# A change to a kernel

A Trainium2 kernel in Tile for eight cores. Each change is traced through the code before it is run; then its result is given, and at the end why.

## The inputs

From the reference program:

~~~python
kernel_name = 'mk_cond_seq_d2_seqx_r4_7568c9'
~~~

The reference program's inputs, by name, type and shape, before any split over the cores:

~~~text
x: bfloat16 [128, 64, 256]
cond_1024: bfloat16 [128, 256]
L0_cond_mat_qkv_w: bfloat16 [768, 256]
L0_cond_q_bias: bfloat16 [256]
L0_cond_v_bias: bfloat16 [256]
L0_cond_scale_mul: bfloat16 [1, 16, 1, 1]
L0_cond_proj_w: bfloat16 [256, 256]
L0_cond_proj_b: bfloat16 [256]
L0_cond_ada_w: bfloat16 [1536, 256]
L0_cond_ada_b: bfloat16 [1536]
L0_cond_fc1_w: bfloat16 [1024, 256]
L0_cond_fc1_b: bfloat16 [1024]
L0_cond_fc2_w: bfloat16 [256, 1024]
L0_cond_fc2_b: bfloat16 [256]
L1_cond_norm_g: bfloat16 [256]
L1_cond_norm_b: bfloat16 [256]
L1_cond_Wq: bfloat16 [256, 256]
L1_cond_bq: bfloat16 [256]
L1_cond_Wk: bfloat16 [256, 256]
L1_cond_bk: bfloat16 [256]
L1_cond_Wv: bfloat16 [256, 256]
L1_cond_bv: bfloat16 [256]
L1_cond_emb_W: bfloat16 [256, 512]
L1_cond_emb_b: bfloat16 [512]
L1_cond_sn_g: bfloat16 [256]
L1_cond_sn_b: bfloat16 [256]
L1_cond_out_W: bfloat16 [256, 256]
L1_cond_out_b: bfloat16 [256]
~~~

## The kernel

This version passes the check below.

~~~python
import math
from contextlib import ExitStack, nullcontext
import concourse.bass as bass
import concourse.tile as tile
from concourse import mybir
from concourse.libnrt import PhysicalAddress, get_dma_mask_from_physical, logical_to_physical_core_id
BF = mybir.dt.bfloat16
F32 = mybir.dt.float32
AF = mybir.ActivationFunctionType
OP = mybir.AluOpType
AX = mybir.AxisListType
ET = mybir.EngineType
NT = 8
NCH = 4
LAG = 2
TPC = 2
CT = 256
def input_shard_spec():
    ax = ("core_a", "core_b", "hbm")
    return {"x": (ax, None, None), "cond_1024": (ax, None)}
def kernel(tc, ins, outs):
    nc = tc.nc
    out = outs[0]
    V, S, G, PE = nc.vector, nc.scalar, nc.gpsimd, nc.tensor
    groups = [list(range(8))]
    with ExitStack() as es:
        cst = es.enter_context(tc.tile_pool(name="cst", bufs=1))
        wk = es.enter_context(tc.tile_pool(name="wk", bufs=3))
        ps_a = es.enter_context(tc.tile_pool(name="ps_a", bufs=7, space=bass.MemoryType.PSUM))
        ps_b = es.enter_context(tc.tile_pool(name="ps_b", bufs=1, space=bass.MemoryType.PSUM))
        dr = es.enter_context(tc.tile_pool(name="dr", bufs=1, space=bass.MemoryType.DRAM))
        def C(shape, dt, name):
            return cst.tile(shape, dt, name=name)
        def W(shape, dt, name, tag=None, bufs=None):
            return wk.tile(shape, dt, name=name, tag=tag or name, **({"bufs": bufs} if bufs else {}))
        def PA(shape, dt, name):
            return ps_a.tile(shape, dt, name=name, tag="A")
        def PB(shape, dt, name):
            return ps_b.tile(shape, dt, name=name, tag="B")
        S.preload_act_table_set("natural_log_exp_and_others")
        startup = tc.manual_schedule(engines={ET.PE, ET.DVE, ET.Activation, ET.Pool})
        startup.__enter__()
        ident = C([128, 128], BF, "ident")
        G.memset(ident[:], 0.0)
        G.affine_select(out=ident[:], in_=ident[:], compare_op=OP.not_equal, fill=1.0, base=0,
                        pattern=[[-1, 128]], channel_multiplier=1)
        nhalf = C([128, NT], F32, "nhalf")
        G.memset(nhalf[:], -0.5)
        ones = C([128, 256], BF, "ones")
        V.memset(ones[:], 0.0)
        V.memset(ones[0:1, :], 1.0)
        x_sb = C([128, NT, 256], BF, "x_sb")
        xv = ins["x"][:, :, :].rearrange("s l c -> (s l) c").rearrange("(t p) c -> p t c", p=128)
        cond_sb = C([16, 256], BF, "cond_sb")
        adaT = C([128, 2, 1536], BF, "adaT")
        qkvT = C([128, 2, 768], BF, "qkvT")
        projT = C([128, 2, 256], BF, "projT")
        fc1T = C([128, 2, 1024], BF, "fc1T")
        fc2T = C([128, 8, 256], BF, "fc2T")
        ada_w = ins["L0_cond_ada_w"]
        def row(name, n, eng):
            t = C([1, n], BF, "r_" + name)
            eng.dma_start(out=t[:], in_=ins[name][:].unsqueeze(0))
            return t
        nc.scalar.dma_start(out=cond_sb[:], in_=ins["cond_1024"][:, :])
        nc.sync.dma_start(out=x_sb[:, 0:2], in_=xv[:, 0:2])
        nc.sync.dma_start_transpose(out=adaT[:, :, 512:1280], in_=ada_w[512:1280, :])
        nc.sync.dma_start_transpose(out=qkvT[:], in_=ins["L0_cond_mat_qkv_w"][:, :])
        adab = row("L0_cond_ada_b", 1536, nc.scalar)
        qb = row("L0_cond_q_bias", 256, nc.scalar)
        smr = C([1, 16], BF, "smr")
        nc.scalar.dma_start(out=smr[:], in_=ins["L0_cond_scale_mul"][:, :, :, :].rearrange("a h b c -> a (h b c)"))
        nc.sync.dma_start(out=x_sb[:, 2:8], in_=xv[:, 2:8])
        nc.sync.dma_start_transpose(out=adaT[:, :, 0:512], in_=ada_w[0:512, :])
        vbias = row("L0_cond_v_bias", 256, nc.scalar)
        projb = row("L0_cond_proj_b", 256, nc.scalar)
        nc.sync.dma_start_transpose(out=projT[:], in_=ins["L0_cond_proj_w"][:, :])
        nc.sync.dma_start_transpose(out=adaT[:, :, 1280:1536], in_=ada_w[1280:1536, :])
        nc.sync.dma_start_transpose(out=fc1T[:], in_=ins["L0_cond_fc1_w"][:, :])
        nc.sync.dma_start_transpose(out=fc2T[:], in_=ins["L0_cond_fc2_w"][:, :])
        wz = C([128, 512], BF, "wz")
        V.memset(wz[:], 0.0)
        gblk = C([128, 8], BF, "gblk")
        V.tensor_reduce(out=gblk[:], in_=ident[:].rearrange("p (a b) -> p a b", b=16), axis=AX.X, op=OP.max)
        onehot = C([128, 4, 64], BF, "onehot")
        V.tensor_copy(onehot[:], ident[:, :4].unsqueeze(2).to_broadcast([128, 4, 64]))
        gsum = C([128, 32], BF, "gsum")
        G.memset(gsum[:], 0.0)
        G.tensor_copy(gsum[:, 0:8], gblk[:])
        e16 = C([1, 128], BF, "e16")
        G.memset(e16[:], 0.0)
        selg = C([128, 4, 8], BF, "selg")
        G.tensor_copy(selg[:], ident[:].rearrange("p (j a) -> p j a", a=32)[:, :, 0:8])
        expd = C([128, 4, 128], BF, "expd")
        G.tensor_copy(expd[:].rearrange("p j (a b) -> p j a b", b=16),
                      selg[:].unsqueeze(3).to_broadcast([128, 4, 8, 16]))
        def layer_norm(src, eps, act=False):
            st = W([128, TPC, 6], F32, "st")
            mv = W([128, TPC, 2], F32, "mv")
            for t in range(TPC):
                V.bn_stats(st[:, t], src[:, t])
            for t in range(TPC):
                V.bn_aggr(mv[:, t], st[:, t])
            rs = W([128, TPC], F32, "rs")
            ve = W([128, TPC], F32, "ve")
            V.tensor_scalar(ve[:], mv[:, :, 1], eps, None, OP.add)
            G.tensor_tensor(rs[:], ve[:], nhalf[:, :TPC], OP.pow)
            xh = W([128, TPC, 256], BF, "xh")
            if act:
                nb = W([128, TPC], F32, "nb")
                V.scalar_tensor_tensor(nb[:], mv[:, :, 0], -1.0, rs[:], OP.mult, OP.mult)
                for t in range(TPC):
                    S.activation(xh[:, t], src[:, t], AF.Identity, scale=rs[:, t:t + 1], bias=nb[:, t:t + 1])
                return xh
            for t in range(TPC):
                V.tensor_scalar(xh[:, t], src[:, t], mv[:, t, 0:1], rs[:, t:t + 1], OP.subtract, OP.mult)
            return xh
        w = PB([128, 512], F32, "warm")
        for _ in range(8):
            PE.matmul(w[:], lhsT=ident[:], rhs=wz[:], start=True, stop=True)
        ctp = PA([128, 2, 16], BF, "ctp")
        for k in range(2):
            PE.transpose(ctp[:, k], cond_sb[:, 128 * k:128 * k + 128], ident[:16, :16])
        ex = C([128, 32], F32, "ex")
        S.activation(ex[:], ctp[:].rearrange("p a b -> p (a b)"), AF.Exp, scale=-1.0)
        xh0 = layer_norm(x_sb[:, 0:2], 1e-6)
        V.tensor_scalar(ex[:], ex[:], 1.0, None, OP.add)
        V.reciprocal(ex[:], ex[:])
        scT = C([128, 2, 16], BF, "scT")
        V.tensor_tensor(scT[:].rearrange("p a b -> p (a b)"), ex[:], ctp[:].rearrange("p a b -> p (a b)"), OP.mult)
        smp = PB([128, 1], F32, "smp")
        for j in range(2):
            G.tensor_copy(e16[:, 32 * j:32 * j + 8], smr[:, 8 * j:8 * j + 8])
        PE.matmul(smp[:], lhsT=e16[:], rhs=ones[0:1, 0:1], start=True, stop=True)
        lsc = C([128, 1], F32, "lsc")
        V.tensor_scalar(lsc[:], smp[:], float(math.log(100.0)), 10.0 * math.log(2.0), OP.min, OP.add)
        def ada_pair(i):
            adp = PB([128, 4, 16], F32, "adp")
            for blk in range(4):
                col = (512, 1024)[blk // 2] + 256 * i + 128 * (blk % 2)
                for k in range(2):
                    PE.matmul(adp[:, blk], lhsT=adaT[:, k, col:col + 128], rhs=scT[:, k], start=(k == 0), stop=False)
                PE.matmul(adp[:, blk], lhsT=adab[:, col:col + 128], rhs=ones[0:1, :16], start=False, stop=True)
            sc = C([128, 2, 16], BF, f"sc{i}")
            V.tensor_scalar(sc[:], adp[:, 0:2], 1.0, None, OP.add)
            sh = C([128, 2, 16], BF, f"sh{i}")
            V.tensor_copy(sh[:], adp[:, 2:4])
            return sc, sh
        state0 = {}
        def dense(src, name, tag):
            t = cst.tile([128, 2, 16, 64], BF, name=name, tag=tag)
            for c in range(NCH):
                state0["dense"] = G.tensor_copy(t[:, :, 4 * c:4 * c + 4], src[:, :, 4 * c:4 * c + 4].unsqueeze(3).to_broadcast([128, 2, 4, 64]))
            return t[:].rearrange("p k s l -> p k (s l)")
        sc1, sh1 = ada_pair(0)
        P_ = {"S1": dense(sc1[:], "S1", "D0"), "sc1": sc1, "sh1": sh1}
        P_["H1"] = dense(sh1[:], "H1", "D2")
        def columns(rowt, n, name, dt=F32):
            p = PB([128, n], F32, "colp")
            for k in range(n):
                PE.matmul(p[:, k:k + 1], lhsT=rowt[:, 128 * k:128 * k + 128], rhs=ones[0:1, 0:1], start=True, stop=True)
            t = C([128, n], dt, name)
            state0["columns"] = V.tensor_copy(t[:], p[:])
            return t
        qbc = columns(qb, 2, "qbc")
        start_end = state0["columns"]
        pool_end = state0["dense"]
        startup.__exit__(None, None, None)
        brow = C([128, 5, 256], BF, "brow")
        with tc.issue_after(pool_end.ins):
            G.memset(brow[:], 0.0)
        def gammas():
            gmp = PB([16, 512], F32, "gmp")
            for k in range(2):
                PE.matmul(gmp[:], lhsT=scT[:, k], rhs=adaT[:, k, 0:512], start=(k == 0), stop=False)
            PE.matmul(gmp[:], lhsT=ones[0:1, :16], rhs=adab[:, 0:512], start=False, stop=True)
            gms = C([16, 512], BF, "gms")
            S.activation(gms[:], gmp[:], AF.Copy)
            gmd = dr.tile([16, 512], BF, name="gmd")
            nc.sync.dma_start(out=gmd[:], in_=gms[:])
            Gam = C([128, NT, 512], BF, "Gam")
            gv = gmd[:].rearrange("(t two) c -> two t c", two=2)
            for h in range(2):
                nc.sync.dma_start(out=Gam[64 * h:64 * h + 64], in_=gv[h:h + 1].broadcast_to([64, NT, 512]))
            return Gam
        def transposed(xh):
            tp = PA([128, 2, 256], BF, "tp")
            for t in range(TPC):
                for k in range(2):
                    PE.transpose(tp[:, k, 128 * t:128 * t + 128], xh[:, t, 128 * k:128 * k + 128], ident[:])
            return tp
        def tok(c):
            return slice(CT * c, CT * c + CT)
        x1 = C([128, NT, 256], BF, "x1")
        x2 = C([128, NT, 256], BF, "x2")
        y_out = x1
        state = {"last_exp0": None, "last_gelu": None, "exps": 0, "gelus": 0}
        def after_gelu():
            return tc.issue_after(state["last_gelu"].ins) if state["last_gelu"] is not None else nullcontext()
        Vas = []
        for i in range(NCH):
            va = C([128, TPC, 16, 17], BF, f"va{i}")
            G.memset(va[:, :, :, 16:17], 1.0)
            Vas.append(va)
        def attn(c, safe):
            cs = slice(2 * c, 2 * c + 2)
            if c == 0 and not safe:
                xh = xh0
            else:
                with (nullcontext() if safe else tc.issue_after(start_end.ins)):
                    xh = layer_norm(x_sb[:, cs], 1e-6)
            yield
            tp = transposed(xh)
            xm = W([128, 2, CT], BF, "xm")
            V.tensor_tensor(xm[:], tp[:], P_["S1"][:, :, tok(c)], OP.mult)
            V.tensor_tensor(xm[:], xm[:], P_["H1"][:, :, tok(c)], OP.add)
            yield
            raw = W([128, 2, 2, CT], BF, "raw", bufs=3)
            sq = W([128, 2, 2, CT], BF, "sq", bufs=2)
            for i in range(2):
                p = PA([128, 2, CT], F32, "qkp")
                for m in range(2):
                    col = 256 * i + 128 * m
                    for k in range(2):
                        PE.matmul(p[:, m], lhsT=qkvT[:, k, col:col + 128], rhs=xm[:, k], start=(k == 0), stop=(k == 1))
                if i == 0:
                    for m in range(2):
                        S.activation(raw[:, i, m], p[:, m], AF.Identity, bias=qbc[:, m:m + 1])
                        S.activation(sq[:, i, m], p[:, m], AF.Square, bias=qbc[:, m:m + 1])
                else:
                    S.activation(raw[:, i], p[:], AF.Copy)
                    S.activation(sq[:, i], p[:], AF.Square)
            vp = PA([128, TPC, 256], F32, "vp")
            for t in range(TPC):
                for k in range(2):
                    PE.matmul(vp[:, t], lhsT=xm[:, k, 128 * t:128 * t + 128], rhs=qkvT[:, k, 512:768], start=(k == 0), stop=(k == 1))
            va = Vas[c]
            S.activation(va[:, :, :, 0:16], vp[:].rearrange("p t (h d) -> p t h d", d=16), AF.Copy)
            yield
            ssp = PA([128, CT], F32, "ssp")
            for j in range(4):
                PE.matmul(ssp[32 * j:32 * j + 32], lhsT=gsum[:], rhs=sq[:, j // 2, j % 2], start=True, stop=True, tile_position=(0, 32 * j))
            ssm = W([128, CT], F32, "ssm")
            V.tensor_scalar(ssm[:], ssp[:], 1e-24, None, OP.max)
            S.activation(ssm[:], ssm[:], AF.Ln, scale=float(2 ** 20))
            rT = W([128, CT], BF, "rT")
            S.activation(rT[:], ssm[:], AF.Exp, scale=-0.5, bias=lsc[:])
            yield
            nrm = W([128, 2, 2, CT], BF, "nrm", bufs=3)
            for i in range(2):
                rp = PA([128, 2, CT], F32, "rp")
                for m in range(2):
                    PE.matmul(rp[:, m], lhsT=expd[:, 2 * i + m], rhs=rT[:], start=True, stop=True)
                V.tensor_tensor(nrm[:, i], raw[:, i], rp[:], OP.mult)
            odd = W([128, 2, 2, CT], BF, "odd", bufs=3)
            state["odd"] = nc.sync.dma_start(out=odd[0:112], in_=nrm[16:128])
            if c == 0 and not safe:
                P_["Gam"] = gammas()
                proj_bias()
                ffn_params()
                l1_params()
            srcs = (nrm, odd)
            yield
            nm4 = None
            if safe:
                mxr = W([128, TPC, 4, 32], BF, "mxr", bufs=1)
                V.memset(mxr[:], 0.0)
                mx = W([128, 4, TPC, 4], BF, "mx", bufs=1)
                spq = [PA([128, 512], F32, "spq") for _ in range(4)]
                for par in range(2):
                    for m in range(2):
                        for t in range(TPC):
                            for s in range(2):
                                for g in range(4):
                                    o = (t * 4 + m * 2 + par) * 64
                                    a, b = 32 * g, 32 * g + 16
                                    tk = slice(128 * t + 64 * s, 128 * t + 64 * s + 64)
                                    PE.matmul(spq[g][64 * s:64 * s + 64, o:o + 64], lhsT=srcs[par][a:b, 0, m, tk],
                                              rhs=srcs[par][a:b, 1, m, tk], start=True, stop=True, tile_position=(a, 64 * s))
                for g in range(4):
                    V.tensor_reduce(out=mx[:, g], in_=spq[g][:].rearrange("p (t j k) -> p t j k", t=2, k=64),
                                    axis=AX.X, op=OP.max)
                for rg in range(4):
                    for t in range(TPC):
                        V.tensor_copy(mxr[:, t, rg, 0:16].rearrange("p (g j) -> p g j", j=4), mx[:, :, t])
                mtp = PA([128, CT], BF, "mtp")
                for t in range(TPC):
                    PE.transpose(mtp[:, 128 * t:128 * t + 128], mxr[:, t].rearrange("p a b -> p (a b)"), ident[:])
                nm4 = W([128, CT], BF, "nm4", bufs=1)
                V.tensor_scalar(nm4[:], mtp[:], -1.0, None, OP.mult)
            P = W([128, 4, TPC, 4, 64], BF, "P", tag="big", bufs=3)
            sp = [PA([128, 512], F32, "sp") for _ in range(4)]
            for par in range(2):
                for m in range(2):
                    for t in range(TPC):
                        for s in range(2):
                            for g in range(4):
                                j = m * 2 + par
                                o = (t * 4 + j) * 64
                                a, b = 32 * g, 32 * g + 16
                                tk = slice(128 * t + 64 * s, 128 * t + 64 * s + 64)
                                PE.matmul(sp[g][64 * s:64 * s + 64, o:o + 64], lhsT=srcs[par][a:b, 1, m, tk], rhs=srcs[par][a:b, 0, m, tk],
                                          start=True, stop=not safe, tile_position=(a, 64 * s))
                                if safe:
                                    PE.matmul(sp[g][64 * s:64 * s + 64, o:o + 64], lhsT=P_["sel"][a:b, 4 * g + j], rhs=nm4[a:b, tk],
                                              start=False, stop=True, tile_position=(a, 64 * s))
            for g in range(4):
                e = S.activation(P[:, g].rearrange("p t j q -> p (t j q)"), sp[g][:], AF.Exp)
            state["last_exp0"] = e
            state["exps"] += 1
            yield
            rec = W([128, TPC, 16], F32, "rec")
            on = W([128, TPC, 16, 16], BF, "on")
            for t in range(TPC):
                o_ = PA([128, 16, 17], F32, "op")
                for h in range(16):
                    m, g, par = h // 8, (h % 8) // 2, h % 2
                    for s in range(2):
                        PE.matmul(o_[64 * s:64 * s + 64, h], lhsT=P[64 * s:64 * s + 64, g, t, m * 2 + par], rhs=va[64 * s:64 * s + 64, t, h],
                                  start=True, stop=True, tile_position=(64 * s, 64 * s))
                V.reciprocal(rec[:, t], o_[:, :, 16])
                V.tensor_tensor(on[:, t], o_[:, :, 0:16], rec[:, t].unsqueeze(2).to_broadcast([128, 16, 16]), OP.mult)
            yield
            tp2 = transposed(on[:].rearrange("p t h d -> p t (h d)"))
            oT = W([128, 2, CT], BF, "oT")
            S.activation(oT[:], tp2[:], AF.Copy)
            yield
            pp = PA([128, TPC, 256], F32, "pp")
            for t in range(TPC):
                for k in range(2):
                    PE.matmul(pp[:, t], lhsT=oT[:, k, 128 * t:128 * t + 128], rhs=projT[:, k], start=(k == 0), stop=False)
                PE.matmul(pp[:, t], lhsT=ones[:, :128], rhs=brow[:, 0], start=False, stop=True)
            tt = W([128, TPC, 256], BF, "tt")
            V.tensor_tensor(tt[:], pp[:], P_["Gam"][:, cs, 0:256], OP.mult)
            V.tensor_tensor(x1[:, cs], tt[:], x_sb[:, cs], OP.add)
            yield
        def proj_bias():
            vbc = columns(vbias, 2, "vbc", BF)
            pbp = PB([1, 256], F32, "pbp")
            for k in range(2):
                PE.matmul(pbp[:], lhsT=vbc[:, k:k + 1], rhs=projT[:, k], start=(k == 0), stop=False)
            PE.matmul(pbp[:], lhsT=ones[0:1, 0:1], rhs=projb[:], start=False, stop=True)
            V.tensor_copy(brow[0:1, 0], pbp[:])
        def ffn_params():
            fc1b = row("L0_cond_fc1_b", 1024, nc.sync)
            nc.sync.dma_start(out=brow[0:1, 1], in_=ins["L0_cond_fc2_b"][:].unsqueeze(0))
            sc2, sh2 = ada_pair(1)
            P_["S2"] = dense(sc2[:], "S2", "D1")
            P_["H2"] = dense(sh2[:], "H2", "D3")
            P_.update(sc2=sc2, sh2=sh2, f1c=columns(fc1b, 8, "f1c"))
        def ffn(c):
            cs = slice(2 * c, 2 * c + 2)
            xh = layer_norm(x1[:, cs], 1e-6)
            yield
            tp = transposed(xh)
            xm = W([128, 2, CT], BF, "xm")
            V.tensor_tensor(xm[:], tp[:], P_["S2"][:, :, tok(c)], OP.mult)
            V.tensor_tensor(xm[:], xm[:], P_["H2"][:, :, tok(c)], OP.add)
            yield "exps"
            hT = W([128, 8, CT], BF, "hT", tag="big", bufs=3)
            for q in range(4):
                hp = PA([128, 2, CT], F32, "hp")
                for fi in range(2):
                    f = 2 * q + fi
                    for k in range(2):
                        PE.matmul(hp[:, fi], lhsT=fc1T[:, k, 128 * f:128 * f + 128], rhs=xm[:, k], start=(k == 0), stop=(k == 1))
                with (tc.issue_after(state["last_exp0"].ins) if state["last_exp0"] is not None else nullcontext()):
                    for fi in range(2):
                        f = 2 * q + fi
                        state["last_gelu"] = S.activation(hT[:, f], hp[:, fi], AF.Gelu, bias=P_["f1c"][:, f:f + 1])
                if q % 2:
                    yield
            state["gelus"] += 1
            fp = PA([128, TPC, 256], F32, "fp")
            for t in range(TPC):
                for f in range(8):
                    PE.matmul(fp[:, t], lhsT=hT[:, f, 128 * t:128 * t + 128], rhs=fc2T[:, f], start=(f == 0), stop=False)
                PE.matmul(fp[:, t], lhsT=ones[:, :128], rhs=brow[:, 1], start=False, stop=True)
            tt = W([128, TPC, 256], BF, "tt")
            V.tensor_tensor(tt[:], fp[:], P_["Gam"][:, cs, 256:512], OP.mult)
            V.tensor_tensor(x2[:, cs], tt[:], x1[:, cs], OP.add)
            yield
        def l1_params():
            quiet = tc.issue_after(pool_end.ins)
            quiet.__enter__()
            W1 = C([128, 2, 768], BF, "W1")
            later = tc.issue_after(state["odd"].ins)
            later.__enter__()
            for i, n in enumerate(("L1_cond_Wq", "L1_cond_Wk", "L1_cond_Wv")):
                nc.sync.dma_start(out=W1[:, :, 256 * i:256 * i + 256], in_=ins[n][:, :].rearrange("(k p) o -> p k o", p=128))
            vb_col = C([4, 256], BF, "vb_col")
            for i, n in enumerate(("L1_cond_norm_g", "L1_cond_norm_b", "L1_cond_sn_g", "L1_cond_sn_b")):
                nc.sync.dma_start(out=vb_col[i:i + 1, :], in_=ins[n][:].unsqueeze(0))
            bq = row("L1_cond_bq", 256, nc.sync)
            bv = row("L1_cond_bv", 256, nc.sync)
            embW = C([128, 2, 512], BF, "embW")
            nc.sync.dma_start(out=embW[:], in_=ins["L1_cond_emb_W"][:, :].rearrange("(k p) o -> p k o", p=128))
            embb = row("L1_cond_emb_b", 512, nc.sync)
            outW = C([128, 2, 256], BF, "outW")
            nc.sync.dma_start(out=outW[:], in_=ins["L1_cond_out_W"][:, :].rearrange("(k p) o -> p k o", p=128))
            nc.sync.dma_start(out=brow[0:1, 4], in_=ins["L1_cond_out_b"][:].unsqueeze(0))
            Gt = C([128, NT, 256], BF, "Gt")
            cv = ins["cond_1024"][:, :].rearrange("(t two) c -> two t c", two=2)
            for h in range(2):
                nc.sync.dma_start(out=Gt[64 * h:64 * h + 64], in_=cv[h:h + 1].broadcast_to([64, NT, 256]))
            later.__exit__(None, None, None)
            vcp = PB([128, 2, 4], BF, "vcp")
            for k in range(2):
                PE.transpose(vcp[:, k], vb_col[:, 128 * k:128 * k + 128], ident[:4, :4])
            vc = C([128, 2, 4], F32, "vc")
            V.tensor_copy(vc[:], vcp[:])
            nb_bf = C([128, 2], BF, "nb_bf")
            V.tensor_copy(nb_bf[:], vcp[:, :, 1])
            W1g = C([128, 2, 768], BF, "W1g")
            for k in range(2):
                G.tensor_tensor(W1g[:, k], W1[:, k], vc[:, k, 0:1].to_broadcast([128, 768]), OP.mult)
            hsum = C([128, 2, 16], F32, "hsum")
            wqv = W1g[:, :, 0:256].rearrange("p k (h d) -> p k h d", d=16)
            V.tensor_reduce(out=hsum[:], in_=wqv, axis=AX.X, op=OP.add)
            V.tensor_scalar(hsum[:], hsum[:], 1.0 / 16, None, OP.mult)
            for k in range(2):
                V.tensor_tensor(wqv[:, k], wqv[:, k], hsum[:, k].unsqueeze(2).to_broadcast([128, 16, 16]), OP.subtract)
            outWh = C([128, 2, 256], BF, "outWh")
            G.tensor_scalar(outWh[:], outW[:], 0.5, None, OP.mult)
            qbf = C([1, 256], F32, "qbf")
            for i, (col, br) in enumerate(((0, bq), (512, bv))):
                p = PB([1, 256], F32, "qvp")
                for k in range(2):
                    PE.matmul(p[:], lhsT=nb_bf[:, k:k + 1], rhs=W1[:, k, col:col + 256], start=(k == 0), stop=False)
                PE.matmul(p[:], lhsT=ones[0:1, 0:1], rhs=br[:], start=False, stop=True)
                if i == 0:
                    bsum = C([1, 16], F32, "bsum")
                    pv = p[:].rearrange("p (h d) -> p h d", d=16)
                    V.tensor_reduce(out=bsum[:], in_=pv, axis=AX.X, op=OP.add)
                    V.tensor_scalar(bsum[:], bsum[:], 1.0 / 16, None, OP.mult)
                    V.tensor_tensor(qbf[:].rearrange("p (h d) -> p h d", d=16), pv, bsum[:].unsqueeze(2).to_broadcast([1, 16, 16]), OP.subtract)
                    G.tensor_copy(brow[0:1, 2], qbf[:])
                else:
                    V.tensor_copy(brow[0:1, 3], p[:])
            emp = PB([128, 4, 16], F32, "emp")
            for blk in range(4):
                for k in range(2):
                    PE.matmul(emp[:, blk], lhsT=embW[:, k, 128 * blk:128 * blk + 128], rhs=scT[:, k], start=(k == 0), stop=False)
                PE.matmul(emp[:, blk], lhsT=embb[:, 128 * blk:128 * blk + 128], rhs=ones[0:1, :16], start=False, stop=True)
            em1 = C([128, 2, 16], F32, "em1")
            V.tensor_scalar(em1[:], emp[:, 0:2], 1.0, None, OP.add)
            Ac = C([128, 2, 16], BF, "Ac")
            Bc = C([128, 2, 16], BF, "Bc")
            for k in range(2):
                V.tensor_scalar(Ac[:, k], em1[:, k], vc[:, k, 2:3], None, OP.mult)
                V.scalar_tensor_tensor(Bc[:, k], em1[:, k], vc[:, k, 3:4], emp[:, 2 + k], OP.mult, OP.add)
            P_["Ad"] = dense(Ac[:], "Ad", "D0")
            P_["Bd"] = dense(Bc[:], "Bd", "D1")
            qc0 = columns(brow[0:1, 2], 2, "qc0")
            qshift = C([128, 2], F32, "qshift")
            G.tensor_scalar(qshift[:], qc0[:], -40.0, None, OP.add)
            noh = C([128, 4, 64], BF, "noh")
            G.tensor_scalar(noh[:], onehot[:, 0:4], -1.0, None, OP.mult)
            mkrs = []
            for i in range(3):
                t = C([128, 256], BF, f"mkr{i}")
                G.memset(t[:], 0.0)
                mkrs.append(t)
            nohv = noh[:].rearrange("p a b -> p (a b)")
            g2 = C([128, 2], BF, "g2")
            V.tensor_reduce(out=g2[:], in_=gblk[:].rearrange("p (g a) -> p a g", a=2), axis=AX.X, op=OP.max)
            v1s, ctxs = [], []
            for i in range(3):
                t = C([128, 2, 4, 34], BF, f"ctx{i}")
                G.tensor_copy(t[:, :, :, 32:34].rearrange("p s j a -> p (s j) a"), g2[:].unsqueeze(1).to_broadcast([128, 8, 2]))
                ctxs.append(t)
                t = C([128, TPC, 8, 33], BF, f"v1_{i}")
                G.memset(t[:, :, :, 32:33], 1.0)
                v1s.append(t)
            onec = C([128, 1], BF, "onec")
            G.memset(onec[:], 1.0)
            wsq = W([128, 2, 256], BF, "wsq", tag="u")
            G.tensor_tensor(wsq[:], W1g[:, :, 0:256], W1g[:, :, 0:256], OP.mult)
            n2p = PB([1, 256], F32, "n2p")
            for k in range(2):
                PE.matmul(n2p[:], lhsT=onec[:], rhs=wsq[:, k], start=(k == 0), stop=(k == 1))
            bad = W([1, 256], F32, "bad", tag="th")
            V.tensor_scalar(bad[:], n2p[:], (110.0 / 16.0) ** 2, None, OP.is_gt)
            G.tensor_tensor(qbf[:], qbf[:], qbf[:], OP.mult)
            V.scalar_tensor_tensor(bad[:], qbf[:], 100.0, bad[:], OP.is_gt, OP.max)
            V.scalar_tensor_tensor(bad[:, 0:16], smr[:], math.log(80.0), bad[:, 0:16], OP.is_gt, OP.max)
            badr = C([1, 1], F32, "badr")
            V.tensor_reduce(out=badr[:], in_=bad[:], axis=AX.X, op=OP.max)
            flag = C([1, 1], mybir.dt.int32, "flag")
            V.tensor_copy(flag[:], badr[:])
            state["late"] = G.tensor_copy(W([128, 8], BF, "latet")[:], gblk[:])
            quiet.__exit__(None, None, None)
            P_.update(W1g=W1g, outWh=outWh, Gt=Gt, mkrs=mkrs, v1s=v1s, ctxs=ctxs, nohv=nohv, g2=g2, qshift=qshift, qc0=qc0, Ac=Ac, Bc=Bc, flag=flag)
        def open_collective():
            land = C([128, 7, NT, 256], BF, "land")
            land2 = dr.tile([128, 7, NT, 256], BF, name="land2")
            cc = es.enter_context(tc.collective(replica_groups=groups, shared_outs=[land[:], land2[:]], sems=NCH + 1))
            tc.add_manual_dep(cc.barrier_signals[0], state["late"].ins.name,
                              mybir.DependencyInfo(mybir.DependencyClass.NoSync, mybir.DependencyReason.DATA), reason="after the attention")
            P_.update(land=land, land2=land2, cc=cc)
        def layer1(c, safe):
            W1g, outWh, Gt, mkrs, v1s, ctxs, nohv, g2, qshift = (P_[k] for k in ("W1g", "outWh", "Gt", "mkrs", "v1s", "ctxs", "nohv", "g2", "qshift"))
            cs = slice(2 * c, 2 * c + 2)
            xh = layer_norm(x2[:, cs], 1e-5, True)
            yield
            tp = transposed(xh)
            xn = W([128, 2, CT], BF, "xn", tag="xm")
            S.activation(xn[:], tp[:], AF.Copy)
            yield
            ktp = PA([128, 2, CT], F32, "ktp")
            for m in range(2):
                for k in range(2):
                    PE.matmul(ktp[:, m], lhsT=W1g[:, k, 256 + 128 * m:384 + 128 * m], rhs=xn[:, k], start=(k == 0), stop=(k == 1))
            mk = W([128, 2, 4], BF, "mk")
            V.tensor_reduce(out=mk[:], in_=ktp[:].rearrange("p m (s l) -> p m s l", l=64), axis=AX.X, op=OP.max)
            mkp = PA([4, 256], BF, "mkp")
            for m in range(2):
                PE.transpose(mkp[:, 128 * m:128 * m + 128], mk[:, m], ident[:])
            mkr = mkrs[c % 3]
            V.tensor_copy(mkr[0:4], mkp[:])
            yield "gelus"
            kp = PA([128, TPC, 256], F32, "kp")
            for t in range(TPC):
                for k in range(2):
                    PE.matmul(kp[:, t], lhsT=xn[:, k, 128 * t:128 * t + 128], rhs=W1g[:, k, 256:512], start=(k == 0), stop=False)
                PE.matmul(kp[:, t], lhsT=nohv[:, 128 * t:128 * t + 128], rhs=mkr[:], start=False, stop=True)
            Ek = W([128, TPC, 256], BF, "Ek")
            with after_gelu():
                S.activation(Ek[:], kp[:], AF.Exp)
            vp = PA([128, TPC, 256], F32, "v1p")
            for t in range(TPC):
                for k in range(2):
                    PE.matmul(vp[:, t], lhsT=xn[:, k, 128 * t:128 * t + 128], rhs=W1g[:, k, 512:768], start=(k == 0), stop=False)
                PE.matmul(vp[:, t], lhsT=ones[:, :128], rhs=brow[:, 3], start=False, stop=True)
            v1 = v1s[c % 3]
            S.activation(v1[:, :, :, 0:32], vp[:].rearrange("p t (g d) -> p t g d", d=32), AF.Copy)
            yield
            nmq = None
            if safe:
                qn = PA([128, TPC, 256], F32, "qn")
                for t in range(TPC):
                    for k in range(2):
                        PE.matmul(qn[:, t], lhsT=xn[:, k, 128 * t:128 * t + 128], rhs=W1g[:, k, 0:256], start=(k == 0), stop=False)
                    PE.matmul(qn[:, t], lhsT=ones[:, :128], rhs=brow[:, 2], start=False, stop=True)
                mq = W([128, TPC, 16], BF, "mq", bufs=1)
                V.tensor_reduce(out=mq[:], in_=qn[:].rearrange("p t (h d) -> p t h d", d=16), axis=AX.X, op=OP.max)
                mqp = PA([16, CT], BF, "mqp")
                for t in range(TPC):
                    PE.transpose(mqp[:, 128 * t:128 * t + 128], mq[:, t], ident[:])
                nmq = W([16, CT], BF, "nmq", bufs=1)
                V.tensor_scalar(nmq[:], mqp[:], -1.0, None, OP.mult)
            qp = PA([128, 2, CT], F32, "q1p")
            for m in range(2):
                for k in range(2):
                    PE.matmul(qp[:, m], lhsT=W1g[:, k, 128 * m:128 * m + 128], rhs=xn[:, k], start=(k == 0), stop=(k == 1 and not safe))
                if safe:
                    PE.matmul(qp[:, m], lhsT=P_["exph"][:, m], rhs=nmq[:], start=False, stop=True)
            Eq = W([128, 2, CT], BF, "Eq", tag="oT")
            with after_gelu():
                for m in range(2):
                    S.activation(Eq[:, m], qp[:, m], AF.Exp, bias=(P_["qc0"] if safe else qshift)[:, m:m + 1])
            yield
            cp = [PA([128, 4, 64], F32, "cp") for _ in range(2)]
            for t in range(TPC):
                for m in range(2):
                    for s in range(2):
                        for g in range(4):
                            PE.matmul(cp[s][32 * g:32 * g + 32, 2 * t + m, 0:33],
                                      lhsT=Ek[64 * s:64 * s + 64, t, 128 * m + 32 * g:128 * m + 32 * g + 32],
                                      rhs=v1[64 * s:64 * s + 64, t, 4 * m + g], start=True, stop=True, tile_position=(64 * s, 32 * g))
            rd = W([128, 2, 4], F32, "rd")
            mr = W([128, 8, 2], BF, "mr")
            for s in range(2):
                V.reciprocal(rd[:, s], cp[s][:, :, 32])
            V.tensor_tensor(mr[:], g2[:].unsqueeze(1).to_broadcast([128, 8, 2]),
                            rd[:].rearrange("p s j -> p (s j)").unsqueeze(2).to_broadcast([128, 8, 2]), OP.mult)
            ctx = ctxs[c % 3]
            for s in range(2):
                V.tensor_tensor(ctx[:, s, :, 0:32].rearrange("p j (a l) -> p j a l", l=16),
                                cp[s][:, :, 0:32].rearrange("p j (a l) -> p j a l", l=16),
                                mr[:, 4 * s:4 * s + 4].unsqueeze(3).to_broadcast([128, 4, 2, 16]), OP.mult)
            yield
            yn = W([128, TPC, 2, 4, 32], BF, "yn", tag="on")
            rq = W([128, 4, 4, 2], F32, "rq")
            yp = [PA([128, 4, 64], F32, "yp") for _ in range(4)]
            for t in range(TPC):
                for m in range(2):
                    for s in range(2):
                        for g in range(4):
                            PE.matmul(yp[g][64 * s:64 * s + 64, 2 * t + m, 0:34],
                                      lhsT=Eq[32 * g:32 * g + 32, m, 128 * t + 64 * s:128 * t + 64 * s + 64],
                                      rhs=ctx[32 * g:32 * g + 32, s, 2 * t + m], start=True, stop=True, tile_position=(32 * g, 64 * s))
            for g in range(4):
                V.reciprocal(rq[:, g], yp[g][:, :, 32:34])
                V.tensor_tensor(yn[:, :, :, g].rearrange("p t m (a l) -> p (t m) a l", l=16),
                                yp[g][:, :, 0:32].rearrange("p j (a l) -> p j a l", l=16),
                                rq[:, g].unsqueeze(3).to_broadcast([128, 4, 2, 16]), OP.mult)
            yield
            yh = layer_norm(yn[:].rearrange("p t m g l -> p t (m g l)"), 1e-5, True)
            yield
            tp3 = transposed(yh)
            hm = W([128, 2, CT], BF, "hm")
            V.tensor_tensor(hm[:], tp3[:], P_["Ad"][:, :, tok(c)], OP.mult)
            G.tensor_tensor(hm[:], hm[:], P_["Bd"][:, :, tok(c)], OP.add)
            th = W([128, 2, CT], BF, "th")
            with after_gelu():
                S.activation(th[:], hm[:], AF.Tanh, scale=0.5)
            yield
            u = W([128, 2, CT], BF, "u")
            V.tensor_tensor(u[:], hm[:], th[:], OP.mult)
            yield
            fp = PA([128, TPC, 256], F32, "fop")
            for t in range(TPC):
                ts_ = slice(128 * t, 128 * t + 128)
                for k in range(2):
                    PE.matmul(fp[:, t], lhsT=hm[:, k, ts_], rhs=outWh[:, k], start=(k == 0), stop=False)
                for k in range(2):
                    PE.matmul(fp[:, t], lhsT=u[:, k, ts_], rhs=outWh[:, k], start=False, stop=False)
                PE.matmul(fp[:, t], lhsT=ones[:, :128], rhs=brow[:, 4], start=False, stop=True)
            tt = W([128, TPC, 256], BF, "tt")
            V.tensor_tensor(tt[:], fp[:], Gt[:, cs], OP.mult)
            (G if c < NCH - 1 else V).tensor_tensor(y_out[:, cs], tt[:], x2[:, cs], OP.add)
        entered = []
        def ship(cs, dst_tile, sem):
            cc = P_["cc"]
            for arm in tc.SwitchCoreId([ET.Pool], n=128):
                r = arm.logical % 8
                if r == 0:
                    if not entered:
                        cc.wait_entry_barrier(synchronizes=[])
                    continue
                dst = logical_to_physical_core_id(arm.logical - r, arm.node_id_4)
                pa = PhysicalAddress.from_phys(dst, node_id=arm.node_id_4)
                cc.remote_dma(dst_tile[:, r - 1, cs], y_out[:, cs], remote_sem=sem, pid=pa.pnc, routing_id=pa.rid,
                              dma_engine_mask=get_dma_mask_from_physical(arm.pa.phys, dst))
            entered.append(1)
        ov = out[:, :, :].rearrange("s l c -> (s l) c").rearrange("(r t p) c -> p r t c", r=8, p=128)
        def store(cs, src_tile, sem):
            cc = P_["cc"]
            for arm in tc.SwitchCoreId([ET.Pool, ET.SP], n=128):
                if arm.logical % 8 == 0:
                    nsend = sum(bin(get_dma_mask_from_physical(logical_to_physical_core_id(arm.logical + r, arm.node_id_4), arm.pa.phys)).count("1") for r in range(1, 8))
                    cc.wait_inc(sem, nsend, acquire=[src_tile[:, :, cs]])
                    nc.sync.dma_start(out=ov[:, 0, cs], in_=y_out[:, cs])
                    for r in range(7):
                        nc.sync.dma_start(out=ov[:, r + 1, cs], in_=src_tile[:, r, cs])
        def cslice(c):
            return slice(2 * c, 2 * c + 2)
        def chunk(c, safe, deliver):
            yield from attn(c, safe)
            yield from ffn(c)
            yield from layer1(c, safe)
            if deliver:
                if c == 0:
                    open_collective()
                cc = P_["cc"]
                ship(cslice(c), P_["land"], cc.sems[c])
                yield
                if c:
                    store(cslice(c - 1), P_["land"], cc.sems[c - 1])
        def wavefront(gens, lag):
            n = len(gens)
            prog, need, done = [0] * n, [None] * n, [False] * n
            while not all(done):
                for c in range(n):
                    if done[c] or (c and not done[c - 1] and prog[c - 1] - prog[c] < lag):
                        continue
                    if need[c] is not None and state[need[c]] < n:
                        continue
                    try:
                        need[c] = next(gens[c])
                        prog[c] += 1
                    except StopIteration:
                        done[c] = True
        wavefront([chunk(c, False, True) for c in range(NCH)], LAG)
        land, land2, cc, flag, sc1, sc2, sh1 = (P_[k] for k in ("land", "land2", "cc", "flag", "sc1", "sc2", "sh1"))
        store(cslice(NCH - 1), land, cc.sems[NCH - 1])
        unsafe = nc.values_load(flag[0:1, 0:1], min_val=0, max_val=1)
        state.update(last_exp0=None, last_gelu=None, exps=0, gelus=0)
        with tc.If(unsafe != 0):
            sel = W([128, 16, 64], BF, "sel", tag="sq", bufs=2)
            selr = C([128, 32], F32, "selr")
            V.tensor_reduce(out=selr[:], in_=ident[:].rearrange("p (g r) -> p r g", r=32), axis=AX.X, op=OP.max)
            V.tensor_copy(sel[:], selr[:, 0:16].unsqueeze(2).to_broadcast([128, 16, 64]))
            P_["sel"] = sel
            exph = W([16, 2, 128], BF, "exph", tag="hm")
            V.tensor_copy(exph[:].rearrange("p m (a b) -> p m a b", b=16),
                          ident[0:16, 0:16].rearrange("p (m a) -> p m a", a=8).unsqueeze(3).to_broadcast([16, 2, 8, 16]))
            eh = C([16, 2, 128], BF, "eh")
            V.tensor_copy(eh[:], exph[:])
            P_["exph"] = eh
            P_["S1"] = dense(sc1[:], "S1", "D0")
            P_["S2"] = dense(sc2[:], "S2", "D1")
            P_["H1"] = dense(sh1[:], "H1", "D2")
            P_["H2"] = dense(P_["sh2"][:], "H2", "D3")
            for step in (lambda c: attn(c, True), ffn):
                for c in range(NCH):
                    for _ in step(c):
                        pass
            P_["Ad"] = dense(P_["Ac"][:], "Ad", "D0")
            P_["Bd"] = dense(P_["Bc"][:], "Bd", "D1")
            for c in range(NCH):
                for _ in layer1(c, True):
                    pass
            ship(slice(0, NT), land2, cc.sems[NCH])
            store(slice(0, NT), land2, cc.sems[NCH])
~~~

## The check

Each version is built for the chip and then run in the instruction-level simulator with its race detector on. The run must end, and the outputs must be finite and agree with the reference within bounds. A version can fail by a data race, a semaphore race, a deadlock, NaN or inf, wrong values, a read of memory that it has not written, or a refusal by the build. The simulator fills memory that was never written with NaN and refuses most reads of bytes that still belong to an earlier tile. Tile gives a tile its slot at its first write; tiles of one tag take their slots in the order in which the code first writes them, while other ready work may be reordered; a deadlock over slots is found when the kernel is built.

## Change 1, to the kernel above

~~~diff
--- before.py
+++ after.py
@@ -12,7 +12,7 @@
 ET = mybir.EngineType
 NT = 8
 NCH = 4
-LAG = 2
+LAG = 1
 TPC = 2
 CT = 256
 def input_shard_spec():
@@ -78,6 +78,24 @@
         nc.sync.dma_start_transpose(out=adaT[:, :, 1280:1536], in_=ada_w[1280:1536, :])
         nc.sync.dma_start_transpose(out=fc1T[:], in_=ins["L0_cond_fc1_w"][:, :])
         nc.sync.dma_start_transpose(out=fc2T[:], in_=ins["L0_cond_fc2_w"][:, :])
+        fc1b = row("L0_cond_fc1_b", 1024, nc.sync)
+        W1 = C([128, 2, 768], BF, "W1")
+        for i, n in enumerate(("L1_cond_Wq", "L1_cond_Wk", "L1_cond_Wv")):
+            nc.sync.dma_start(out=W1[:, :, 256 * i:256 * i + 256], in_=ins[n][:, :].rearrange("(k p) o -> p k o", p=128))
+        vb_col = C([4, 256], BF, "vb_col")
+        for i, n in enumerate(("L1_cond_norm_g", "L1_cond_norm_b", "L1_cond_sn_g", "L1_cond_sn_b")):
+            nc.sync.dma_start(out=vb_col[i:i + 1, :], in_=ins[n][:].unsqueeze(0))
+        bq = row("L1_cond_bq", 256, nc.sync)
+        bv = row("L1_cond_bv", 256, nc.sync)
+        embW = C([128, 2, 512], BF, "embW")
+        nc.sync.dma_start(out=embW[:], in_=ins["L1_cond_emb_W"][:, :].rearrange("(k p) o -> p k o", p=128))
+        embb = row("L1_cond_emb_b", 512, nc.sync)
+        outW = C([128, 2, 256], BF, "outW")
+        nc.sync.dma_start(out=outW[:], in_=ins["L1_cond_out_W"][:, :].rearrange("(k p) o -> p k o", p=128))
+        Gt = C([128, NT, 256], BF, "Gt")
+        cv = ins["cond_1024"][:, :].rearrange("(t two) c -> two t c", two=2)
+        for h in range(2):
+            nc.sync.dma_start(out=Gt[64 * h:64 * h + 64], in_=cv[h:h + 1].broadcast_to([64, NT, 256]))
         wz = C([128, 512], BF, "wz")
         V.memset(wz[:], 0.0)
         gblk = C([128, 8], BF, "gblk")
@@ -342,8 +360,8 @@
             PE.matmul(pbp[:], lhsT=ones[0:1, 0:1], rhs=projb[:], start=False, stop=True)
             V.tensor_copy(brow[0:1, 0], pbp[:])
         def ffn_params():
-            fc1b = row("L0_cond_fc1_b", 1024, nc.sync)
             nc.sync.dma_start(out=brow[0:1, 1], in_=ins["L0_cond_fc2_b"][:].unsqueeze(0))
+            nc.sync.dma_start(out=brow[0:1, 4], in_=ins["L1_cond_out_b"][:].unsqueeze(0))
             sc2, sh2 = ada_pair(1)
             P_["S2"] = dense(sc2[:], "S2", "D1")
             P_["H2"] = dense(sh2[:], "H2", "D3")
@@ -383,27 +401,6 @@
         def l1_params():
             quiet = tc.issue_after(pool_end.ins)
             quiet.__enter__()
-            W1 = C([128, 2, 768], BF, "W1")
-            later = tc.issue_after(state["odd"].ins)
-            later.__enter__()
-            for i, n in enumerate(("L1_cond_Wq", "L1_cond_Wk", "L1_cond_Wv")):
-                nc.sync.dma_start(out=W1[:, :, 256 * i:256 * i + 256], in_=ins[n][:, :].rearrange("(k p) o -> p k o", p=128))
-            vb_col = C([4, 256], BF, "vb_col")
-            for i, n in enumerate(("L1_cond_norm_g", "L1_cond_norm_b", "L1_cond_sn_g", "L1_cond_sn_b")):
-                nc.sync.dma_start(out=vb_col[i:i + 1, :], in_=ins[n][:].unsqueeze(0))
-            bq = row("L1_cond_bq", 256, nc.sync)
-            bv = row("L1_cond_bv", 256, nc.sync)
-            embW = C([128, 2, 512], BF, "embW")
-            nc.sync.dma_start(out=embW[:], in_=ins["L1_cond_emb_W"][:, :].rearrange("(k p) o -> p k o", p=128))
-            embb = row("L1_cond_emb_b", 512, nc.sync)
-            outW = C([128, 2, 256], BF, "outW")
-            nc.sync.dma_start(out=outW[:], in_=ins["L1_cond_out_W"][:, :].rearrange("(k p) o -> p k o", p=128))
-            nc.sync.dma_start(out=brow[0:1, 4], in_=ins["L1_cond_out_b"][:].unsqueeze(0))
-            Gt = C([128, NT, 256], BF, "Gt")
-            cv = ins["cond_1024"][:, :].rearrange("(t two) c -> two t c", two=2)
-            for h in range(2):
-                nc.sync.dma_start(out=Gt[64 * h:64 * h + 64], in_=cv[h:h + 1].broadcast_to([64, NT, 256]))
-            later.__exit__(None, None, None)
             vcp = PB([128, 2, 4], BF, "vcp")
             for k in range(2):
                 PE.transpose(vcp[:, k], vb_col[:, 128 * k:128 * k + 128], ident[:4, :4])
~~~

### Trace

1. The diff, in order.
- `LAG = 2` becomes `LAG = 1`: this alters the trace order of the four `chunk` generators in `wavefront`, hence the order of first writes in the tags of `wk` (default `bufs=3`) and in tag "A" of `ps_a` (`bufs=7`).
- The loads of `fc1b`, `W1`, `vb_col`, `bq`, `bv`, `embW`, `embb`, `outW` and `Gt` move into the startup section, on `nc.sync`, after the `fc2T` transpose. Shapes stay the same; all are in `cst`.
- `ffn_params` loses the `fc1b` load and gains the DMA into `brow[0:1, 4]`.
- `l1_params` loses these loads and the `later = tc.issue_after(state["odd"].ins)` bracket.

2. Names after the move. `l1_params` reads `vb_col`, `W1`, `bq`, `bv`, `embW`, `embb`, `outW` and `Gt`; `ffn_params` reads `fc1b`. None is assigned inside those functions now, so each resolves to the enclosing `kernel` scope. No later line of `kernel` rebinds one of them; `layer1` makes its own local `Gt` from `P_`. Each tile is written by its DMA before the first traced reader. The closing lines are the added `C(...)` and `row(...)` statements themselves.

3. Is `brow[0:1, 4]` written after the memset? `G.memset(brow[:], 0.0)` is traced right after `startup.__exit__`, and `ffn_params` runs from chunk 0's attention later, so the write-after-write is tracked. The reader is `rhs=brow[:, 4]` in `layer1`, later still. This closes.

4. Do the moved DMAs upset the transposes? All transposes are issued from SP, one stream. The Trainium skill's DMA page says a transpose next to ordinary DMAs needs nothing. The manual section names PE, DVE, Activation and Pool, and the moved DMAs are on SP, outside it. The removed bracket was an ordering edge on the SP queue only; the data dependencies of the loads remain. No space is added, because the same tiles exist as before.

5. The wavefront by hand with `lag = 1`. A chunk is skipped if `prog[c - 1] - prog[c] < lag`. First pass: c=0 goes to 1; c=1 sees 1-0=1 and goes to 1; c=2 sees 1-0=1; c=3 likewise. Second pass: c=0 goes to 2, c=1 sees 2-1=1, and so on. All four chunks therefore run in lockstep: stage n of chunks 0, 1, 2, 3, then stage n+1 of chunks 0, 1, 2, 3. Before, with a difference of 2, chunk 3 trailed chunk 0 by several stages. Now four chunks are open at one stage over tags with three slots. Which stages can still release?

6. Stages 1 and 2. `xh` has 3 slots: `xh0`, chunk 1, chunk 2. Chunk 3's `xh` needs `xh0` released, which needs chunk 0's `tp`. That `tp` is the first stage-2 tile of tag "A" and waits for nothing of chunk 3, so it proceeds. Chunk 3's `xm` needs chunk 0's `xm` released by `qkp`, `qkp`, `vp` of chunk 0, all in one stage, and these follow chunk 3's `tp` in tag "A". That `tp` needs only `xh`; it holds one of 7 banks meanwhile. No cycle.

7. Stages 3 to 5. `sq` has 2 slots, `raw` 3. Chunk 2's two `qkp` tiles wait for `sq` of chunk 0, and chunk 3's two wait also: 4 held banks. Chunk 0's `ssp` takes a fifth, reads `sq`, and releases it. Chunk 3's `sq` can then be written without `raw`; chunk 3's `raw` gets its slot after chunk 0's two `rp`. Those come after `ssp` of chunk 3, which needs only `sq`. This proceeds.

8. Stages 6 to 9. Chunk 3's `P` is the fourth of tag "big", so its four `sp` banks are held until chunk 0's two `op` tiles: 4+2=6 of 7. Chunk 3's `nrm` waits for chunk 0's `sp` matmuls with two `rp` held: 2+4=6 of 7. `on` and `oT` each leave one or two banks held. These close by the count of 7.

9. Stage 11, the `ffn` one. `xm = W([128, 2, CT], BF, "xm")` is written for chunks 0, 1, 2, filling 3 slots. Chunk 3's `xm` needs chunk 0's `xm` released. The readers of chunk 0's `xm` are all eight `fc1T` matmul pairs: `rhs=xm[:, k]` for q = 0, 1, 2, 3. The gate `yield "exps"` is already met, since `exps` reached 4 at stage 6.

10. Stages 12 and 13. `if q % 2: yield` splits the q loop: q=0,1 in stage 12 and q=2,3 in stage 13. In lockstep the order of `hp` tiles in tag "A" is: chunk 0 q0 q1, chunk 1 q0 q1, chunk 2 q0 q1, chunk 3 q0 q1, and only then chunk 0 q2 q3. Tiles of one tag are first written in code order. Now the chain:
- chunk 0's `hp` q2 must follow the first write of chunk 3's `hp` q0;
- chunk 3's `hp` q0 reads chunk 3's `xm`;
- chunk 3's `xm` has no slot until chunk 0's `xm` is released;
- that release needs chunk 0's matmuls into `hp` q2 and q3.
Could another `xm` slot come free instead? Chunks 1 and 2 also have their q2 and q3 after chunk 3's q0. No. Free banks in "A" do not help either, since the block is first-write order. The cycle closes on itself.

11. The old lag in the same place: with a difference of 2, chunk 0's q2 and q3 are traced before chunk 3 reaches its stage 11, so the chain does not form. The moved DMAs play no part.

12. Remaining places. In `layer1`, `xn` shares tag "xm" and is read by `ktp`, `kp`, `v1p` and `q1p` over several stages, with chunk 3's `ktp` before chunk 0's `kp` in tag "A": the same cycle again. `mkrs[c % 3]`, `v1s` and `ctxs` are plain tiles with tracked reuse and are not needed for the finding.

13. Weighing. The moved loads close; the lockstep gives a slot cycle between `xm` and `hp`, independent of timing, and it should be found while the kernel is built. The forecast is a deadlock over slots, met before any run.

Verdict before the run: it deadlocks (chance of passing: 4 in 100).

### Result

The version deadlocked.

~~~text
concourse.bass_interp.DeadlockException: Deadlock detected!
Tile raw_412 (needed by I-419, InstActivation from kernel.py::246) is waiting for a slot of tag 'raw' (without tag= or offset=, a tile's tag is its name) of pool 'wk' (bufs=3); all of that tag's slots are held by raw_340, raw_364, raw_388.
Tile Bd_606 (needed by I-607, InstTensorCopy from kernel.py::171) is waiting for a slot of tag 'D1' of pool 'cst' (bufs=1); all of that tag's slots are held by S2_527.
If the tiles on a line above must be live at the same time, raise bufs= for their tag or give some of them another tag.
Core 0, ins I-420, InstActivation from kernel.py::247 deadlocked waiting for instruction I-419, InstActivation from kernel.py::246 to start in instruction I-420
Core 0, ins I-421, InstActivation from kernel.py::246 deadlocked waiting for instruction I-420, InstActivation from kernel.py::247 to start in instruction I-421
Core 0, ins I-422, InstActivation from kernel.py::247 deadlocked waiting for instruction I-420, InstActivation from kernel.py::247 to start in instruction I-422
Core 0, ins I-422, InstActivation from kernel.py::247 deadlocked waiting for instruction I-421, InstActivation from kernel.py::246 to start in instruction I-422
Core 0, ins I-429, InstActivation from kernel.py::250 deadlocked waiting for instruction I-428, InstActivation from kernel.py::249 to start in instruction I-429
Core 0, ins I-467, InstMatmult from kernel.py::260 deadlocked waiting for instruction I-420, InstActivation from kernel.py::247 to complete in instruction I-467
Core 0, ins I-468, InstMatmult from kernel.py::260 deadlocked waiting for instruction I-422, InstActivation from kernel.py::247 to complete in instruction I-468
Core 0, ins I-468, InstMatmult from kernel.py::260 deadlocked waiting for instruction I-467, InstMatmult from kernel.py::260 to start in instruction I-468
[cut]
~~~

## Trying a fix

`raw_412`, chunk 3's, finds three slots held by `raw_340`, `raw_364`, `raw_388`. The `sq` write I-420 must start after the `raw` write I-419, which step 7 overlooked. I-467, an `ssp` matmul, needs I-420. Under `LAG = 1` chunk 3's `ssp` precedes chunk 0's `rp` in tag "A", and only those `rp` tiles let chunk 0's `raw` go: a cycle. `Bd_606` waits for `S2_527`, read by every chunk's `ffn`, so it likely follows from that. The message is cut. One repair is to space the chunks for three slots. Steps 9 to 12 show the same slip in `xm`; `mkrs[c % 3]` would be overwritten before chunk 0's `kp` reads it. Four slots throughout come, by estimate, to about 224000 bytes per partition against about 208 KiB, so that does not fit; this patch changes the `LAG` line.

~~~diff
--- before.py
+++ after.py
@@ -13,5 +13,5 @@
 NT = 8
 NCH = 4
-LAG = 1
+LAG = 2
 TPC = 2
 CT = 256
~~~

With a lag of 2, chunk 0's `ssp` and `rp` are traced before chunk 3's `qkp`, so `raw` is free in time; `xm`, `hp` and `mkrs` regain the order of the passing kernel. The early loads stay. Their tiles, all in `cst`, add no bytes, their names resolve, and `brow[0:1, 4]` still follows the memset. What remains is a hidden fault in the loads' new place among the SP transposes, which seems small. Chance of passing: 94 in 100.

The patched version passed the check.

The run confirms that the chunks spaced again and the early loads pass together; it was not made on a chip. The patch cures the fault and gives up the lockstep, half of the change. No run tested the estimate of "224000 bytes". The moved loads do not stand "among the SP transposes": they follow the last one. `v1s[c % 3]` and `ctxs[c % 3]` share the slip of `mkrs`; the spacing mends them too.

## Why change 1 failed

Tiles of one tag are first written in code order, and a slot is free only after its tile's last use. With the order between the two activations on one `qkp` tile, that decides the case: a first write held back for a slot also holds back what is ordered behind it.

Before the change the lag protected these lines. After a pass of `wavefront` each started chunk stood one stage behind its neighbour, so chunk 3 reached stage 3 in the pass in which chunk 0 traced stage 6, its `nrm` already traced.

On a chip. The build stops while the instructions are being ordered, so no program exists and nothing reaches a chip.

The trace in hindsight. The forecast was right, but by a wrong cause: step 10's `xm` and `hp` cycle is not what the message names. That cycle lies later in the code, and no run shows it by itself.

Step 7 decided wrongly. "Chunk 3's `sq` can then be written without `raw`" is false. Its "4 held banks" omits the `vp` tiles of chunks 2 and 3, traced before chunk 0's `ssp`; with them up to 6 can be held, and `ssp` is the seventh.

Step 12 passes over `mkrs`, `v1s` and `ctxs` as "plain tiles with tracked reuse". Tracking keeps the traced order, and in lockstep that order has chunk 3 overwrite chunk 0's tile before its reader. For `v1s` and `ctxs` that would give wrong values, which the deadlock hid. For `mkrs` it would change only the shift inside `Exp`, which the division by the sum in column 32 of `cp` cancels apart from rounding and range.

Step 5's lockstep count holds. The result does not test steps 8 to 12. The patched version, with `LAG = 2`, does not have the step 10 order, and its pass bears out steps 2 to 4 on the moved loads.

To carry over. When a change narrows the lag between software-pipelined chunks, count the chunks that hold each tag before its first release, and include the instructions that are ordered behind the one waiting for a slot, as I-420 is behind I-419.
